# A change to a kernel

A Trainium2 kernel in Tile for eight cores. Each change is traced through the code before it is run; then its result is given, and at the end why.

## The inputs

From the reference program:

~~~python
kernel_name = 'mk_seq_preln_d1_jaxref_r8_a8c573'
_drawn_inputs = setup_float32
def setup_float32(seed: int=0):
    np.random.seed(seed)
    _w = jnp.asarray
    def _L0_attn_setup():
        import jax, jax.numpy as jnp
        import numpy as np
        B, T, E, H = (2, 256, 128, 16)
        D = E // H
        key = jax.random.key(0)
        k = jax.random.split(key, 6)
        return {'x': jax.random.normal(k[0], (B, T, E), dtype=jnp.float32), 'w_att_val': jax.random.normal(k[1], (H, D, D), dtype=jnp.float32) * (6.0 / D) ** 0.5, 'wv_w': jax.random.normal(k[2], (E, E), dtype=jnp.float32) * E ** (-0.5), 'wv_b': jnp.zeros((E,), dtype=jnp.float32), 'out_w': jax.random.normal(k[3], (E, E), dtype=jnp.float32) * E ** (-0.5), 'out_b': jnp.zeros((E,), dtype=jnp.float32)}
    _L0_attn_in = _L0_attn_setup()
    def _L0_ffn_setup():
        import jax, jax.numpy as jnp
        import numpy as np
        B, T, C, E, K, CAP, H = (8, 256, 128, 8, 2, 512, 512)
        key = jax.random.key(0)
        ks = jax.random.split(key, 6)
        s = 0.02
        return {'x': jax.random.normal(ks[0], (B, T, C), jnp.float32), 'rw1': s * jax.random.normal(ks[1], (C, H), jnp.float32), 'rb1': jnp.zeros((H,), jnp.float32), 'rw2': s * jax.random.normal(ks[2], (H, E), jnp.float32), 'rb2': jnp.zeros((E,), jnp.float32), 'ew1': s * jax.random.normal(ks[3], (E, C, H), jnp.float32), 'eb1': jnp.zeros((E, H), jnp.float32), 'ew2': s * jax.random.normal(ks[4], (E, H, C), jnp.float32), 'eb2': jnp.zeros((E, C), jnp.float32)}
    _L0_ffn_in = _L0_ffn_setup()
    _d = {'L0_attn_x': _L0_attn_in['x'], 'L0_attn_w_att_val': _L0_attn_in['w_att_val'], 'L0_attn_wv_w': _L0_attn_in['wv_w'], 'L0_attn_wv_b': _L0_attn_in['wv_b'], 'L0_attn_out_w': _L0_attn_in['out_w'], 'L0_attn_out_b': _L0_attn_in['out_b'], 'L0_ffn_rw1': _L0_ffn_in['rw1'], 'L0_ffn_rb1': _L0_ffn_in['rb1'], 'L0_ffn_rw2': _L0_ffn_in['rw2'], 'L0_ffn_rb2': _L0_ffn_in['rb2'], 'L0_ffn_ew1': _L0_ffn_in['ew1'], 'L0_ffn_eb1': _L0_ffn_in['eb1'], 'L0_ffn_ew2': _L0_ffn_in['ew2'], 'L0_ffn_eb2': _L0_ffn_in['eb2']}
    _x0 = _d['L0_attn_x']
    _d['L0_attn_x'] = jax.random.normal(jax.random.fold_in(jax.random.key(0), 1), (8, 512, 128), dtype=_x0.dtype)
    del _x0
    return _d
def setup_float32(seed=0):
    import zlib
    import numpy as np
    out = dict(_drawn_inputs(seed))
    spreads = {'L0_attn_wv_b': (0.0, 0.1),
     'L0_attn_out_b': (0.0, 0.1),
     'L0_ffn_rb1': (0.0, 0.1),
     'L0_ffn_rb2': (0.0, 0.1),
     'L0_ffn_eb1': (0.0, 0.757),
     'L0_ffn_eb2': (0.0, 0.1)}
    factors = {'L0_ffn_ew1': 2.693}
    for name, (base, spread) in spreads.items():
        noise = np.random.default_rng([zlib.crc32(name.encode()), seed]).standard_normal(out[name].shape)
        drawn = base * np.exp(spread * noise) if base else spread * noise
        out[name] = jnp.asarray(drawn.astype(out[name].dtype))
    for name, factor in factors.items():
        out[name] = (out[name] * factor).astype(out[name].dtype)
    return out
def setup_inputs():
    return {k: jnp.asarray(v).astype(jnp.bfloat16) for k, v in setup_float32(0).items()}
~~~

## The kernel

This version passes the check below.

~~~python
import numpy as np
import ml_dtypes
import concourse.bass as bass
import concourse.tile as tile
from concourse import mybir
from concourse.replica_groups import get_dma_mask_from_physical
from concourse.libnrt import CoreAddress, logical_to_physical_core_id
BF = mybir.dt.bfloat16
F32 = mybir.dt.float32
AF = mybir.ActivationFunctionType
OP = mybir.AluOpType
PSUM = bass.MemoryType.PSUM
def input_shard_spec():
    return {"L0_attn_x": (("core_a", "core_b", "hbm"), None, None)}
def kernel(tc, ins, outs):
    nc = tc.nc
    out = outs[0]
    x_d = ins["L0_attn_x"]
    NCH, NH, D, E, NE, HID = 4, 16, 8, 128, 8, 512
    cmat = np.zeros((128, 256), np.float32)
    cmat[:, 0:128] = np.eye(128)
    cmat[:, 128:256] = np.triu(np.ones((128, 128)), 1)
    cmat_d = nc.inline_tensor(cmat.astype(ml_dtypes.bfloat16), name="cmat")
    rk = np.zeros((8, 8, 128), np.float32)
    for p in range(8):
        rk[p, :p, :] = 1.0
    rk_d = nc.inline_tensor(rk, name="rankmask")
    with (
        tc.tile_pool(name="const", bufs=1) as cp,
        tc.tile_pool(name="pp", bufs=3) as pp,
        tc.tile_pool(name="wk", bufs=2) as wk,
        tc.tile_pool(name="sc", bufs=2, space=PSUM) as scp,
        tc.tile_pool(name="zp", bufs=2, space=PSUM) as zp,
        tc.tile_pool(name="mp", bufs=1, space=PSUM) as mp,
        tc.tile_pool(name="op", bufs=1, space=PSUM) as op_,
    ):
        xt = cp.tile([128, NCH, E], BF, name="xt")
        nc.sync.dma_start(out=xt[:], in_=x_d.rearrange("b (p c) e -> p (b c) e", c=NCH))
        cm = cp.tile([128, 256], BF, name="cm")
        nc.sync.dma_start(out=cm[:], in_=cmat_d[:])
        ident, tri = cm[:, 0:128], cm[:, 128:256]
        wbd = cp.tile([128, 4, 128], BF, name="wbd")
        nc.gpsimd.memset(wbd[:], 0.0)
        watt = ins["L0_attn_w_att_val"].rearrange("(g j) d e -> j d g e", j=4)
        for j in range(4):
            nc.sync.dma_start(out=wbd[32 * j:32 * j + 8, :, 32 * j:32 * j + 8], in_=watt[j])
        wvn = cp.tile([128, 128], BF, name="wvn")
        nc.sync.dma_start(out=wvn[:], in_=ins["L0_attn_wv_w"][:, :])
        won = cp.tile([128, 128], BF, name="won")
        nc.sync.dma_start(out=won[:], in_=ins["L0_attn_out_w"][:, :])
        wvb = cp.tile([128, 1], BF, name="wvb")
        nc.sync.dma_start(out=wvb[:], in_=ins["L0_attn_wv_b"].rearrange("(p o) -> p o", o=1))
        rows = cp.tile([1, 128 + 8], BF, name="rows")
        nc.sync.dma_start(out=rows[:, 0:128], in_=ins["L0_attn_out_b"].rearrange("(o e) -> o e", o=1))
        nc.sync.dma_start(out=rows[:, 128:136], in_=ins["L0_ffn_rb2"].rearrange("(o e) -> o e", o=1))
        outb, rb2 = rows[:, 0:128], rows[:, 128:136]
        wraw = cp.tile([128, 9, HID], BF, name="wraw")
        wlast = cp.tile([128, 9, HID], BF, name="wlast")
        w1 = cp.tile([128, 9, HID], BF, name="w1")
        w2 = cp.tile([128, NE, 4, E], BF, name="w2")
        rw2 = cp.tile([128, 4, NE], BF, name="rw2")
        b2b = cp.tile([128, NE, E], BF, name="b2b")
        rw1_d, ew1_d = ins["L0_ffn_rw1"], ins["L0_ffn_ew1"]
        nc.gpsimd.dma_start(out=wraw[:, 0, :], in_=rw1_d[:, :])
        nc.gpsimd.dma_start(out=wlast[:, 0, :], in_=rw1_d[127:128, :].broadcast_to([128, HID]))
        nc.gpsimd.dma_start(out=wraw[:, 1:9, :], in_=ew1_d.rearrange("e c h -> c e h"))
        nc.gpsimd.dma_start(
            out=wlast[:, 1:9, :],
            in_=ew1_d[:, 127:128, :].rearrange("e c h -> c e h").broadcast_to([128, NE, HID]),
        )
        nc.gpsimd.dma_start(out=rw2[:], in_=ins["L0_ffn_rw2"].rearrange("(j p) e -> p j e", p=128))
        nc.gpsimd.dma_start(out=w2[:], in_=ins["L0_ffn_ew2"].rearrange("e (j p) c -> p e j c", p=128))
        nc.gpsimd.dma_start(
            out=b2b[:],
            in_=ins["L0_ffn_eb2"].rearrange("(o e) c -> o e c", o=1).broadcast_to([128, NE, E]),
        )
        pid = nc.sync.partition_id()
        rmask = cp.tile([8, 128], F32, name="rmask")
        nc.sync.dma_start(out=rmask[:], in_=rk_d[bass.ds(pid, 1)].rearrange("o r m -> (o r) m"))
        cnt_sb = cp.tile([1, 8], F32, name="cnt_sb")
        cnt_all = cp.tile([8, 8], F32, name="cnt_all")
        mine = cp.tile([128, NCH, E], BF, name="mine")
        fin = cp.tile([128, 8, NCH * E], BF, name="fin")
        nc.vector.memset(fin[:].bitcast(mybir.dt.uint32), 0)
        ones_row = cp.tile([1, 128], BF, name="ones_row")
        nc.vector.memset(ones_row[:], 1.0)
        ones_col = cp.tile([128, 1], BF, name="ones_col")
        nc.vector.memset(ones_col[:], 1.0)
        eps = cp.tile([128, 1], F32, name="eps")
        nc.vector.memset(eps[:], 1e-5)
        groups = [list(range(8))]
        with tc.collective(replica_groups=groups, sems=2, shared_outs=[cnt_all[:], fin[:]]) as cc:
            s_cnt, s_fin = cc.sems
            xpad = cp.tile([128, NCH, NH, 32], BF, name="xpad")
            nc.gpsimd.memset(xpad[:].bitcast(mybir.dt.uint32), 0)
            nc.gpsimd.memset(xpad[:, :, :, 8:9], 1.0)
            st = wk.tile([128, NCH, 6], F32, name="st")
            mv = wk.tile([128, NCH, 2], F32, name="mv")
            for c in range(NCH):
                nc.vector.bn_stats(out=st[:, c, :], in_=xt[:, c, :])
            for c in range(NCH):
                nc.vector.bn_aggr(out=mv[:, c, :], in_=st[:, c, :])
            lnv = wk.tile([128, NCH], F32, name="lnv")
            rstd = wk.tile([128, NCH], F32, name="rstd")
            nc.scalar.preload_act_table_set("natural_log_exp_and_others")
            nc.scalar.activation(lnv[:], mv[:, :, 1], AF.Ln, bias=eps[:])
            nc.scalar.activation(rstd[:], lnv[:], AF.Exp, scale=-0.5)
            for c in range(NCH):
                nc.vector.tensor_scalar(
                    out=xpad[:, c, :, 0:8],
                    in0=xt[:, c, :].rearrange("p (h d) -> p h d", d=8),
                    scalar1=mv[:, c, 0:1], scalar2=rstd[:, c:c + 1],
                    op0=OP.subtract, op1=OP.mult,
                )
            xg = cp.tile([128, 4, 512], BF, name="xg")
            xw = cp.tile([128, 4, 512], BF, name="xw")
            scale = 1.0 / float(np.sqrt(8.0))
            def make_group(g):
                t = zp.tile([128, 512], BF, name="z")
                for c in range(NCH):
                    nc.tensor.transpose(t[:, 128 * c:128 * c + 128], xpad[:, c, 4 * g:4 * g + 4, :], ident)
                nc.vector.tensor_copy(out=xg[:, g, :], in_=t[:])
                t2 = zp.tile([128, 512], F32, name="z")
                nc.tensor.matmul(t2[:], lhsT=wbd[:, g, :], rhs=xg[:, g, :], start=True, stop=True)
                if g == 0:
                    nc.scalar.activation(xw[:, g, :], t2[:], AF.Copy, scale=scale)
                else:
                    nc.vector.tensor_scalar(out=xw[:, g, :], in0=t2[:], scalar1=scale, scalar2=None, op0=OP.mult)
            wvT = cp.tile([128, 128], BF, name="wvT")
            woT = cp.tile([128, 128], BF, name="woT")
            xT = cp.tile([128, 512], BF, name="xT")
            vaug = cp.tile([128, NCH, NH, 9], BF, name="vaug")
            xres = cp.tile([128, NCH, E], F32, name="xres")
            nc.gpsimd.memset(vaug[:, :, :, 8:9], 1.0)
            make_group(0)
            t = zp.tile([128, 256], BF, name="z")
            nc.tensor.transpose(t[:, 0:128], wvn[:], ident)
            nc.tensor.transpose(t[:, 128:256], won[:], ident)
            nc.vector.tensor_copy(out=wvT[:], in_=t[:, 0:128])
            nc.vector.tensor_copy(out=woT[:], in_=t[:, 128:256])
            t = zp.tile([128, 512], BF, name="z")
            xn = cp.tile([128, NCH, 128], BF, name="xn")
            nc.gpsimd.tensor_copy(out=xn[:].rearrange("p c (h d) -> p (c h) d", d=8), in_=xpad[:, :, :, 0:8].rearrange("p c h d -> p (c h) d"))
            for c in range(NCH):
                nc.tensor.transpose(t[:, 128 * c:128 * c + 128], xn[:, c, :], ident)
            nc.vector.tensor_copy(out=xT[:], in_=t[:])
            t = zp.tile([128, NCH, NH, 8], F32, name="z")
            for c in range(NCH):
                nc.tensor.matmul(t[:, c, :, :], lhsT=xT[:, 128 * c:128 * c + 128], rhs=wvT[:], start=True, stop=True)
            nc.vector.tensor_copy(out=vaug[:, :, :, 0:8], in_=t[:])
            for g in range(1, 4):
                make_group(g)
            t = zp.tile([128, 128], F32, name="z")
            nc.tensor.matmul(t[:], lhsT=wvb[:].broadcast_to([128, 128]), rhs=woT[:], start=True, stop=False)
            nc.tensor.matmul(t[:], lhsT=ones_row[:], rhs=outb, start=False, stop=True)
            cb = cp.tile([128, 128], F32, name="cb")
            nc.vector.tensor_copy(out=cb[:], in_=t[:])
            for c in range(NCH):
                nc.gpsimd.tensor_tensor(out=xres[:, c, :], in0=xt[:, c, :], in1=cb[:], op=OP.add)
            for i in range(9):
                nc.gpsimd.tensor_tensor(out=w1[:, i, :], in0=wraw[:, i, :], in1=wlast[:, i, :], op=OP.subtract)
            nc.gpsimd.dma_start(out=w1[127:128, 0, :], in_=ins["L0_ffn_rb1"].rearrange("(o h) -> o h", o=1))
            nc.gpsimd.dma_start(out=w1[127:128, 1:9, :], in_=ins["L0_ffn_eb1"].rearrange("(o e) h -> o e h", o=1))
            x1 = cp.tile([128, NCH, E], F32, name="x1")
            x2T = cp.tile([128, NCH, 128], BF, name="x2T")
            yall = cp.tile([128, NCH, NE, E], BF, name="yall")
            mask = cp.tile([128, NCH, NE], BF, name="mask")
            gate = cp.tile([128, NCH, NE], F32, name="gate")
            x2 = [cp.tile([128, 128], BF, name=f"x2_{i}") for i in range(2)]
            for i in range(2):
                nc.gpsimd.memset(x2[i][:, 127:128], 1.0)
            ops_ = {}
            def scores(c, u):
                g, q = divmod(u, 2)
                ps = scp.tile([128, 2, 4, 128], F32, name="s")
                for s in range(4):
                    for jj in range(2):
                        r0 = 32 * (2 * q + jj)
                        nc.tensor.matmul(
                            ps[:, jj, s, :],
                            lhsT=xg[r0:r0 + 9, g, 128 * s:128 * s + 128],
                            rhs=xw[r0:r0 + 9, g, 128 * c:128 * c + 128],
                            start=True, stop=True,
                        )
                pt = pp.tile([128, 2, 4, 128], BF, name="p")
                nc.scalar.activation(pt[:], ps[:], AF.Exp)
                return pt
            def pv(c, u, pt):
                if u == 0:
                    ops_[c] = op_.tile([128, NH, 9], F32, name="o")
                for jj in range(2):
                    h = 2 * u + jj
                    for s in range(4):
                        nc.tensor.matmul(
                            ops_[c][:, h, :], lhsT=pt[:, jj, s, :], rhs=vaug[:, s, h, :],
                            start=(s == 0), stop=(s == 3),
                        )
            def post(c):
                o = ops_[c]
                rz = wk.tile([128, NH, 1], F32, name="rz")
                nc.vector.reciprocal(out=rz[:], in_=o[:, :, 8:9])
                on = wk.tile([128, NH, 8], BF, name="on")
                nc.vector.tensor_tensor(out=on[:], in0=o[:, :, 0:8], in1=rz[:].broadcast_to([128, NH, 8]), op=OP.mult)
                t = zp.tile([128, 128], BF, name="z")
                nc.tensor.transpose(t[:], on[:].rearrange("p h d -> p (h d)"), ident)
                oT = wk.tile([128, 128], BF, name="oT")
                nc.vector.tensor_copy(out=oT[:], in_=t[:])
                t = zp.tile([128, 128], F32, name="z")
                nc.tensor.matmul(t[:], lhsT=oT[:], rhs=woT[:], start=True, stop=True)
                nc.vector.tensor_tensor(out=x1[:, c, :], in0=t[:], in1=xres[:, c, :], op=OP.add)
                st2 = wk.tile([128, 6], F32, name="st2")
                mv2 = wk.tile([128, 2], F32, name="mv2")
                nc.vector.bn_stats(out=st2[:], in_=x1[:, c, :])
                nc.vector.bn_aggr(out=mv2[:], in_=st2[:])
                l2 = wk.tile([128, 1], F32, name="l2")
                r2 = wk.tile([128, 1], F32, name="r2")
                nc.scalar.activation(l2[:], mv2[:, 1:2], AF.Ln, bias=eps[:])
                nc.scalar.activation(r2[:], l2[:], AF.Exp, scale=-0.5)
                xx = x2[c % 2]
                nc.vector.tensor_scalar(
                    out=xx[:, 0:127], in0=x1[:, c, 0:127], scalar1=mv2[:, 0:1], scalar2=r2[:],
                    op0=OP.subtract, op1=OP.mult,
                )
                t = zp.tile([128, 128], BF, name="z")
                nc.tensor.transpose(t[:], xx[:], ident)
                nc.vector.tensor_copy(out=x2T[:, c, :], in_=t[:])
                z = zp.tile([128, 4, 128], F32, name="z")
                for j in range(4):
                    nc.tensor.matmul(z[:, j, :], lhsT=w1[:, 0, 128 * j:128 * j + 128], rhs=x2T[:, c, :], start=True, stop=True)
                hr = wk.tile([128, 4, 128], BF, name="hr")
                nc.vector.tensor_scalar(out=hr[:], in0=z[:], scalar1=0.0, scalar2=None, op0=OP.max)
                lg = zp.tile([128, 8], F32, name="z")
                for j in range(4):
                    nc.tensor.matmul(lg[:], lhsT=hr[:, j, :], rhs=rw2[:, j, :], start=(j == 0), stop=False)
                nc.tensor.matmul(lg[:], lhsT=ones_row[:], rhs=rb2, start=False, stop=True)
                ls = wk.tile([128, 8], F32, name="ls")
                nc.vector.tensor_copy(out=ls[:], in_=lg[:])
                mx = wk.tile([128, 8], F32, name="mx")
                nc.vector.max(out=mx[:], in_=ls[:])
                nc.vector.tensor_scalar(out=mask[:, c, :], in0=ls[:], scalar1=mx[:, 1:2], scalar2=None, op0=OP.is_ge)
                ng = wk.tile([128, 1], F32, name="ng")
                nc.vector.tensor_scalar(out=ng[:], in0=mx[:, 0:1], scalar1=-1.0, scalar2=None, op0=OP.mult)
                ex = wk.tile([128, 8], F32, name="ex")
                nc.scalar.activation(ex[:], ls[:], AF.Exp, bias=ng[:])
                eg = wk.tile([128, 8], F32, name="eg")
                sm = wk.tile([128, 1], F32, name="sm")
                nc.vector.scalar_tensor_tensor(
                    out=eg[:], in0=ls[:], scalar=mx[:, 1:2], in1=ex[:], op0=OP.is_ge, op1=OP.mult, accum_out=sm[:],
                )
                rs = wk.tile([128, 1], F32, name="rs")
                nc.vector.reciprocal(out=rs[:], in_=sm[:])
                nc.vector.tensor_scalar(out=gate[:, c, :], in0=eg[:], scalar1=rs[:], scalar2=None, op0=OP.mult)
            ys = {}
            def ffn(c, e, tail):
                z = zp.tile([128, 4, 128], F32, name="z")
                for j in range(4):
                    nc.tensor.matmul(z[:, j, :], lhsT=w1[:, 1 + e, 128 * j:128 * j + 128], rhs=x2T[:, c, :], start=True, stop=True)
                hh = pp.tile([128, 4, 128], BF, name="h")
                if tail and e % 2 == 0:
                    nc.scalar.activation(hh[:], z[:], AF.Relu)
                else:
                    nc.vector.tensor_scalar(out=hh[:], in0=z[:], scalar1=0.0, scalar2=None, op0=OP.max)
                if e % 4 == 0:
                    ys[c] = mp.tile([128, 4, E], F32, name="m")
                for j in range(4):
                    nc.tensor.matmul(ys[c][:, e % 4, :], lhsT=hh[:, j, :], rhs=w2[:, e, j, :], start=(j == 0), stop=(j == 3))
                if e % 4 == 3:
                    nc.vector.tensor_tensor(out=yall[:, c, e - 3:e + 1, :], in0=ys[c][:], in1=b2b[:, e - 3:e + 1, :], op=OP.add)
            prev = None
            for c in range(NCH):
                for u in range(8):
                    pt = scores(c, u)
                    if prev is not None:
                        pv(*prev)
                        if prev[1] == 7:
                            post(prev[0])
                    prev = (c, u, pt)
                    k = 8 * c + u - 11
                    if 0 <= k:
                        ffn(k // 8, k % 8, False)
            pv(*prev)
            post(3)
            cps = zp.tile([1, 8], F32, name="z")
            for c in range(NCH):
                nc.tensor.matmul(cps[:], lhsT=ones_col[:], rhs=mask[:, c, :], start=(c == 0), stop=(c == 3))
            nc.vector.tensor_copy(out=cnt_sb[:], in_=cps[:])
            inc = cc.remote_dma_broadcast_einops(cnt_all[:], cnt_sb[:], remote_sem=s_cnt, repeat="R p c -> S (R p) c")
            cc.wait_inc(s_cnt, inc, acquire=[cnt_all[:]])
            for k in range(21, 32):
                ffn(k // 8, k % 8, True)
            po = op_.tile([128, NCH, NE], F32, name="o")
            for cq in range(NCH):
                nc.tensor.matmul(
                    po[:], lhsT=tri, rhs=mask[:, cq:cq + 1, :].broadcast_to([128, NCH, NE]), start=(cq == 0), stop=False,
                )
            for cq in range(NCH):
                for c in range(cq + 1, NCH):
                    nc.tensor.matmul(po[:, c, :], lhsT=ident, rhs=mask[:, cq, :], start=False, stop=False)
            for c in range(NCH):
                nc.tensor.matmul(po[:, c, :], lhsT=rmask[:], rhs=cnt_all[:], start=False, stop=(c == 3))
            gk = wk.tile([128, NCH, NE], F32, name="gk")
            nc.vector.scalar_tensor_tensor(out=gk[:], in0=po[:], scalar=512.0, in1=gate[:], op0=OP.is_lt, op1=OP.mult)
            for c in range(NCH):
                acc = wk.tile([128, E], F32, name="acc")
                nc.vector.scalar_tensor_tensor(
                    out=acc[:], in0=yall[:, c, 0, :], scalar=gk[:, c, 0:1], in1=x1[:, c, :], op0=OP.mult, op1=OP.add)
                for e in range(1, NE):
                    last = e == NE - 1
                    nxt = mine[:, c, :] if last else wk.tile([128, E], F32, name="acc")[:]
                    nc.vector.scalar_tensor_tensor(
                        out=nxt, in0=yall[:, c, e, :], scalar=gk[:, c, e:e + 1], in1=acc[:] if e == 1 else cur,
                        op0=OP.mult, op1=OP.add)
                    cur = nxt
            for arm in tc.SwitchCoreId([mybir.EngineType.Pool], n=128):
                r = arm.logical % 8
                if r == 0:
                    total = 0
                    for q in range(1, 8):
                        sender = logical_to_physical_core_id(arm.logical + q, 0)
                        total += bin(get_dma_mask_from_physical(sender, arm.pa.phys)).count("1")
                    cc.wait_inc(s_fin, total, acquire=[fin[:]])
                else:
                    tgt = CoreAddress.from_physical(logical_to_physical_core_id(arm.logical - r, 0))
                    tp = logical_to_physical_core_id(arm.logical - r, 0)
                    cc.remote_dma(
                        fin[:, r, :], mine[:].rearrange("p c e -> p (c e)"), remote_sem=s_fin,
                        pid=tgt.pnc, routing_id=tgt.rid,
                        dma_engine_mask=get_dma_mask_from_physical(arm.pa.phys, tp),
                    )
            ov = out.rearrange("b (p c) e -> p b (c e)", c=NCH)
            nc.sync.dma_start(out=ov[:, 0, :], in_=mine[:].rearrange("p c e -> p (c e)"))
            nc.sync.dma_start(out=ov[:, 1:8, :], in_=fin[:, 1:8, :])
~~~

## The check

Each version is built for the chip and then run in the instruction-level simulator with its race detector on. The run must end, and the outputs must be finite and agree with the reference within bounds. A version can fail by a data race, a semaphore race, a deadlock, NaN or inf, wrong values, a read of memory that it has not written, or a refusal by the build. The simulator fills memory that was never written with NaN and refuses most reads of bytes that still belong to an earlier tile. Tile gives a tile its slot at its first write; tiles of one tag take their slots in the order in which the code first writes them, while other ready work may be reordered; a deadlock over slots is found when the kernel is built.

## Change 1, to the kernel above

~~~diff
--- before.py
+++ after.py
@@ -25,75 +25,83 @@
     for p in range(8):
         rk[p, :p, :] = 1.0
     rk_d = nc.inline_tensor(rk, name="rankmask")
+    SCALE = 1.0 / float(np.sqrt(8.0))
+    groups = [list(range(8))]
     with (
         tc.tile_pool(name="const", bufs=1) as cp,
-        tc.tile_pool(name="pp", bufs=3) as pp,
+        tc.tile_pool(name="pp", bufs=6) as pp,
+        tc.tile_pool(name="hp", bufs=4) as hp,
         tc.tile_pool(name="wk", bufs=2) as wk,
-        tc.tile_pool(name="sc", bufs=2, space=PSUM) as scp,
-        tc.tile_pool(name="zp", bufs=2, space=PSUM) as zp,
+        tc.tile_pool(name="sc", bufs=5, space=PSUM) as scp,
+        tc.tile_pool(name="zp", bufs=1, space=PSUM) as zp,
         tc.tile_pool(name="mp", bufs=1, space=PSUM) as mp,
         tc.tile_pool(name="op", bufs=1, space=PSUM) as op_,
     ):
         xt = cp.tile([128, NCH, E], BF, name="xt")
-        nc.sync.dma_start(out=xt[:], in_=x_d.rearrange("b (p c) e -> p (b c) e", c=NCH))
         cm = cp.tile([128, 256], BF, name="cm")
-        nc.sync.dma_start(out=cm[:], in_=cmat_d[:])
-        ident, tri = cm[:, 0:128], cm[:, 128:256]
         wbd = cp.tile([128, 4, 128], BF, name="wbd")
-        nc.gpsimd.memset(wbd[:], 0.0)
-        watt = ins["L0_attn_w_att_val"].rearrange("(g j) d e -> j d g e", j=4)
-        for j in range(4):
-            nc.sync.dma_start(out=wbd[32 * j:32 * j + 8, :, 32 * j:32 * j + 8], in_=watt[j])
         wvn = cp.tile([128, 128], BF, name="wvn")
-        nc.sync.dma_start(out=wvn[:], in_=ins["L0_attn_wv_w"][:, :])
         won = cp.tile([128, 128], BF, name="won")
-        nc.sync.dma_start(out=won[:], in_=ins["L0_attn_out_w"][:, :])
         wvb = cp.tile([128, 1], BF, name="wvb")
-        nc.sync.dma_start(out=wvb[:], in_=ins["L0_attn_wv_b"].rearrange("(p o) -> p o", o=1))
-        rows = cp.tile([1, 128 + 8], BF, name="rows")
-        nc.sync.dma_start(out=rows[:, 0:128], in_=ins["L0_attn_out_b"].rearrange("(o e) -> o e", o=1))
-        nc.sync.dma_start(out=rows[:, 128:136], in_=ins["L0_ffn_rb2"].rearrange("(o e) -> o e", o=1))
-        outb, rb2 = rows[:, 0:128], rows[:, 128:136]
+        outb = cp.tile([1, 128], BF, name="outb")
+        rb2b = cp.tile([128, NE], BF, name="rb2b")
         wraw = cp.tile([128, 9, HID], BF, name="wraw")
         wlast = cp.tile([128, 9, HID], BF, name="wlast")
         w1 = cp.tile([128, 9, HID], BF, name="w1")
         w2 = cp.tile([128, NE, 4, E], BF, name="w2")
         rw2 = cp.tile([128, 4, NE], BF, name="rw2")
         b2b = cp.tile([128, NE, E], BF, name="b2b")
+        rmask = cp.tile([8, 128], F32, name="rmask")
+        ident, tri = cm[:, 0:128], cm[:, 128:256]
         rw1_d, ew1_d = ins["L0_ffn_rw1"], ins["L0_ffn_ew1"]
-        nc.gpsimd.dma_start(out=wraw[:, 0, :], in_=rw1_d[:, :])
-        nc.gpsimd.dma_start(out=wlast[:, 0, :], in_=rw1_d[127:128, :].broadcast_to([128, HID]))
-        nc.gpsimd.dma_start(out=wraw[:, 1:9, :], in_=ew1_d.rearrange("e c h -> c e h"))
-        nc.gpsimd.dma_start(
+        xpad = cp.tile([128, NCH, NH, 32], BF, name="xpad")
+        nc.gpsimd.memset(wbd[:].bitcast(mybir.dt.uint32), 0)
+        nc.gpsimd.memset(xpad[:].bitcast(mybir.dt.uint32), 0)
+        nc.gpsimd.memset(xpad[:, :, :, 8:9], 1.0)
+        nc.sync.dma_start(out=xt[:], in_=x_d.rearrange("b (p c) e -> p (b c) e", c=NCH))
+        nc.scalar.dma_start(out=cm[:], in_=cmat_d[:])
+        nc.scalar.dma_start(out=wvn[:], in_=ins["L0_attn_wv_w"][:, :])
+        watt = ins["L0_attn_w_att_val"].rearrange("(g j) d e -> j d g e", j=4)
+        for j in range(4):
+            nc.sync.dma_start(out=wbd[32 * j:32 * j + 8, :, 32 * j:32 * j + 8], in_=watt[j])
+        nc.sync.dma_start(out=won[:], in_=ins["L0_attn_out_w"][:, :])
+        nc.sync.dma_start(out=wvb[:], in_=ins["L0_attn_wv_b"].rearrange("(p o) -> p o", o=1))
+        nc.sync.dma_start(out=outb[:], in_=ins["L0_attn_out_b"].rearrange("(o e) -> o e", o=1))
+        nc.sync.dma_start(out=wraw[:, 0, :], in_=rw1_d[:, :])
+        nc.sync.dma_start(out=wlast[:, 0, :], in_=rw1_d[127:128, :].broadcast_to([128, HID]))
+        nc.sync.dma_start(out=wraw[:, 1:9, :], in_=ew1_d.rearrange("e c h -> c e h"))
+        nc.sync.dma_start(
             out=wlast[:, 1:9, :],
             in_=ew1_d[:, 127:128, :].rearrange("e c h -> c e h").broadcast_to([128, NE, HID]),
         )
-        nc.gpsimd.dma_start(out=rw2[:], in_=ins["L0_ffn_rw2"].rearrange("(j p) e -> p j e", p=128))
-        nc.gpsimd.dma_start(out=w2[:], in_=ins["L0_ffn_ew2"].rearrange("e (j p) c -> p e j c", p=128))
-        nc.gpsimd.dma_start(
+        nc.sync.dma_start(out=rw2[:], in_=ins["L0_ffn_rw2"].rearrange("(j p) e -> p j e", p=128))
+        nc.sync.dma_start(
+            out=rb2b[:], in_=ins["L0_ffn_rb2"].rearrange("(o e) -> o e", o=1).broadcast_to([128, NE]))
+        nc.sync.dma_start(out=w2[:], in_=ins["L0_ffn_ew2"].rearrange("e (j p) c -> p e j c", p=128))
+        nc.sync.dma_start(
             out=b2b[:],
             in_=ins["L0_ffn_eb2"].rearrange("(o e) c -> o e c", o=1).broadcast_to([128, NE, E]),
         )
         pid = nc.sync.partition_id()
-        rmask = cp.tile([8, 128], F32, name="rmask")
         nc.sync.dma_start(out=rmask[:], in_=rk_d[bass.ds(pid, 1)].rearrange("o r m -> (o r) m"))
         cnt_sb = cp.tile([1, 8], F32, name="cnt_sb")
         cnt_all = cp.tile([8, 8], F32, name="cnt_all")
         mine = cp.tile([128, NCH, E], BF, name="mine")
         fin = cp.tile([128, 8, NCH * E], BF, name="fin")
-        nc.vector.memset(fin[:].bitcast(mybir.dt.uint32), 0)
         ones_row = cp.tile([1, 128], BF, name="ones_row")
+        ones_col = cp.tile([128, 1], BF, name="ones_col")
+        eps = cp.tile([128, 1], F32, name="eps")
+        vaug = cp.tile([128, NCH, NH, 9], BF, name="vaug")
+        x2 = [cp.tile([128, 128], BF, name=f"x2_{i}") for i in range(2)]
+        nc.vector.memset(eps[:], 1e-5)
         nc.vector.memset(ones_row[:], 1.0)
-        ones_col = cp.tile([128, 1], BF, name="ones_col")
         nc.vector.memset(ones_col[:], 1.0)
-        eps = cp.tile([128, 1], F32, name="eps")
-        nc.vector.memset(eps[:], 1e-5)
-        groups = [list(range(8))]
-        with tc.collective(replica_groups=groups, sems=2, shared_outs=[cnt_all[:], fin[:]]) as cc:
+        nc.gpsimd.memset(vaug[:, :, :, 8:9], 1.0)
+        for i in range(2):
+            nc.gpsimd.memset(x2[i][:, 127:128], 1.0)
+        nc.scalar.preload_act_table_set("natural_log_exp_and_others")
+        with tc.collective(replica_groups=groups, sems=2, shared_outs=[cnt_all[:], fin[:]]) as cc, tc.manual_schedule():
             s_cnt, s_fin = cc.sems
-            xpad = cp.tile([128, NCH, NH, 32], BF, name="xpad")
-            nc.gpsimd.memset(xpad[:].bitcast(mybir.dt.uint32), 0)
-            nc.gpsimd.memset(xpad[:, :, :, 8:9], 1.0)
             st = wk.tile([128, NCH, 6], F32, name="st")
             mv = wk.tile([128, NCH, 2], F32, name="mv")
             for c in range(NCH):
@@ -102,116 +110,92 @@
                 nc.vector.bn_aggr(out=mv[:, c, :], in_=st[:, c, :])
             lnv = wk.tile([128, NCH], F32, name="lnv")
             rstd = wk.tile([128, NCH], F32, name="rstd")
-            nc.scalar.preload_act_table_set("natural_log_exp_and_others")
             nc.scalar.activation(lnv[:], mv[:, :, 1], AF.Ln, bias=eps[:])
             nc.scalar.activation(rstd[:], lnv[:], AF.Exp, scale=-0.5)
+            xn = cp.tile([128, NCH, E], BF, name="xn")
             for c in range(NCH):
                 nc.vector.tensor_scalar(
-                    out=xpad[:, c, :, 0:8],
-                    in0=xt[:, c, :].rearrange("p (h d) -> p h d", d=8),
-                    scalar1=mv[:, c, 0:1], scalar2=rstd[:, c:c + 1],
+                    out=xpad[:, c, :, 0:8], in0=xt[:, c, :].rearrange("p (h d) -> p h d", d=8),
+                    scalar1=mv[:, c, 0:1], scalar2=rstd[:, c:c + 1], op0=OP.subtract, op1=OP.mult,
+                )
+                nc.gpsimd.tensor_scalar(
+                    out=xn[:, c, :], in0=xt[:, c, :], scalar1=mv[:, c, 0:1], scalar2=rstd[:, c:c + 1],
                     op0=OP.subtract, op1=OP.mult,
                 )
+            nc.gpsimd.memset(fin[:].bitcast(mybir.dt.uint32), 0)
             xg = cp.tile([128, 4, 512], BF, name="xg")
             xw = cp.tile([128, 4, 512], BF, name="xw")
-            scale = 1.0 / float(np.sqrt(8.0))
-            def make_group(g):
-                t = zp.tile([128, 512], BF, name="z")
-                for c in range(NCH):
-                    nc.tensor.transpose(t[:, 128 * c:128 * c + 128], xpad[:, c, 4 * g:4 * g + 4, :], ident)
-                nc.vector.tensor_copy(out=xg[:, g, :], in_=t[:])
-                t2 = zp.tile([128, 512], F32, name="z")
-                nc.tensor.matmul(t2[:], lhsT=wbd[:, g, :], rhs=xg[:, g, :], start=True, stop=True)
-                if g == 0:
-                    nc.scalar.activation(xw[:, g, :], t2[:], AF.Copy, scale=scale)
-                else:
-                    nc.vector.tensor_scalar(out=xw[:, g, :], in0=t2[:], scalar1=scale, scalar2=None, op0=OP.mult)
             wvT = cp.tile([128, 128], BF, name="wvT")
             woT = cp.tile([128, 128], BF, name="woT")
             xT = cp.tile([128, 512], BF, name="xT")
-            vaug = cp.tile([128, NCH, NH, 9], BF, name="vaug")
             xres = cp.tile([128, NCH, E], F32, name="xres")
-            nc.gpsimd.memset(vaug[:, :, :, 8:9], 1.0)
-            make_group(0)
-            t = zp.tile([128, 256], BF, name="z")
-            nc.tensor.transpose(t[:, 0:128], wvn[:], ident)
-            nc.tensor.transpose(t[:, 128:256], won[:], ident)
-            nc.vector.tensor_copy(out=wvT[:], in_=t[:, 0:128])
-            nc.vector.tensor_copy(out=woT[:], in_=t[:, 128:256])
-            t = zp.tile([128, 512], BF, name="z")
-            xn = cp.tile([128, NCH, 128], BF, name="xn")
-            nc.gpsimd.tensor_copy(out=xn[:].rearrange("p c (h d) -> p (c h) d", d=8), in_=xpad[:, :, :, 0:8].rearrange("p c h d -> p (c h) d"))
-            for c in range(NCH):
-                nc.tensor.transpose(t[:, 128 * c:128 * c + 128], xn[:, c, :], ident)
-            nc.vector.tensor_copy(out=xT[:], in_=t[:])
-            t = zp.tile([128, NCH, NH, 8], F32, name="z")
-            for c in range(NCH):
-                nc.tensor.matmul(t[:, c, :, :], lhsT=xT[:, 128 * c:128 * c + 128], rhs=wvT[:], start=True, stop=True)
-            nc.vector.tensor_copy(out=vaug[:, :, :, 0:8], in_=t[:])
-            for g in range(1, 4):
-                make_group(g)
-            t = zp.tile([128, 128], F32, name="z")
-            nc.tensor.matmul(t[:], lhsT=wvb[:].broadcast_to([128, 128]), rhs=woT[:], start=True, stop=False)
-            nc.tensor.matmul(t[:], lhsT=ones_row[:], rhs=outb, start=False, stop=True)
             cb = cp.tile([128, 128], F32, name="cb")
-            nc.vector.tensor_copy(out=cb[:], in_=t[:])
-            for c in range(NCH):
-                nc.gpsimd.tensor_tensor(out=xres[:, c, :], in0=xt[:, c, :], in1=cb[:], op=OP.add)
-            for i in range(9):
-                nc.gpsimd.tensor_tensor(out=w1[:, i, :], in0=wraw[:, i, :], in1=wlast[:, i, :], op=OP.subtract)
-            nc.gpsimd.dma_start(out=w1[127:128, 0, :], in_=ins["L0_ffn_rb1"].rearrange("(o h) -> o h", o=1))
-            nc.gpsimd.dma_start(out=w1[127:128, 1:9, :], in_=ins["L0_ffn_eb1"].rearrange("(o e) h -> o e h", o=1))
             x1 = cp.tile([128, NCH, E], F32, name="x1")
             x2T = cp.tile([128, NCH, 128], BF, name="x2T")
             yall = cp.tile([128, NCH, NE, E], BF, name="yall")
             mask = cp.tile([128, NCH, NE], BF, name="mask")
             gate = cp.tile([128, NCH, NE], F32, name="gate")
-            x2 = [cp.tile([128, 128], BF, name=f"x2_{i}") for i in range(2)]
-            for i in range(2):
-                nc.gpsimd.memset(x2[i][:, 127:128], 1.0)
-            ops_ = {}
-            def scores(c, u):
-                g, q = divmod(u, 2)
-                ps = scp.tile([128, 2, 4, 128], F32, name="s")
+            ob = op_.tile([128, 512], F32, name="o")
+            o_r = ob[:, 0:144].rearrange("p (h d) -> p h d", d=9)
+            hop_a = ob[:, 144:208].bitcast(BF)
+            hop_b = ob[:, 256:384]
+            hop_c = ob[:, 384:392]
+            def group_t(g, pool, name):
+                t = pool.tile([128, 512], BF, name=name)
+                for c in range(NCH):
+                    nc.tensor.transpose(t[:, 128 * c:128 * c + 128], xpad[:, c, 4 * g:4 * g + 4, :], ident)
+                nc.vector.tensor_copy(out=xg[:, g, :], in_=t[:])
+            def xw_chunk(c, g0, pool, name, act):
+                n = 4 - g0 if g0 else (1 if c == 0 else 4)
+                t = pool.tile([128, 4, 128], F32, name=name)
+                for g in range(g0, g0 + n):
+                    nc.tensor.matmul(
+                        t[:, g, :], lhsT=wbd[:, g, :], rhs=xg[:, g, 128 * c:128 * c + 128], start=True, stop=True)
+                gs, cs = slice(g0, g0 + n), slice(128 * c, 128 * c + 128)
+                if act:
+                    nc.scalar.activation(xw[:, gs, cs], t[:, gs, :], AF.Copy)
+                else:
+                    nc.vector.tensor_copy(out=xw[:, gs, cs], in_=t[:, gs, :])
+            pss, pts = {}, {}
+            def burst(p):
+                c, g = divmod(p, 4)
+                for j in range(4):
+                    pss[4 * p + j] = scp.tile([128, 4, 128], F32, name="s")
+                for js in ((0, 0), (1, 0), (2, 0), (0, 1), (1, 1), (2, 1), (0, 2), (1, 2), (2, 2), (3, 0),
+                           (0, 3), (1, 3), (2, 3), (3, 1), (3, 2), (3, 3)):
+                    j, s = js
+                    nc.tensor.matmul(
+                        pss[4 * p + j][:, s, :],
+                        lhsT=xg[32 * j:32 * j + 32, g, 128 * s:128 * s + 128],
+                        rhs=xw[32 * j:32 * j + 32, g, 128 * c:128 * c + 128],
+                        start=True, stop=True,
+                    )
+            def expo(m):
+                pt = pts[m] = pp.tile([128, 4, 128], BF, name="p")
+                nc.scalar.activation(pt[:], pss.pop(m)[:], AF.Exp, scale=SCALE)
+            def pv(m):
+                h = m % 16
+                pt = pts.pop(m)
                 for s in range(4):
-                    for jj in range(2):
-                        r0 = 32 * (2 * q + jj)
-                        nc.tensor.matmul(
-                            ps[:, jj, s, :],
-                            lhsT=xg[r0:r0 + 9, g, 128 * s:128 * s + 128],
-                            rhs=xw[r0:r0 + 9, g, 128 * c:128 * c + 128],
-                            start=True, stop=True,
-                        )
-                pt = pp.tile([128, 2, 4, 128], BF, name="p")
-                nc.scalar.activation(pt[:], ps[:], AF.Exp)
-                return pt
-            def pv(c, u, pt):
-                if u == 0:
-                    ops_[c] = op_.tile([128, NH, 9], F32, name="o")
-                for jj in range(2):
-                    h = 2 * u + jj
-                    for s in range(4):
-                        nc.tensor.matmul(
-                            ops_[c][:, h, :], lhsT=pt[:, jj, s, :], rhs=vaug[:, s, h, :],
-                            start=(s == 0), stop=(s == 3),
-                        )
+                    nc.tensor.matmul(
+                        o_r[:, h, :], lhsT=pt[:, s, :], rhs=vaug[:, s, h, :], start=(s == 0), stop=(s == 3))
             def post(c):
-                o = ops_[c]
                 rz = wk.tile([128, NH, 1], F32, name="rz")
-                nc.vector.reciprocal(out=rz[:], in_=o[:, :, 8:9])
+                nc.vector.reciprocal(out=rz[:], in_=o_r[:, :, 8:9])
                 on = wk.tile([128, NH, 8], BF, name="on")
-                nc.vector.tensor_tensor(out=on[:], in0=o[:, :, 0:8], in1=rz[:].broadcast_to([128, NH, 8]), op=OP.mult)
-                t = zp.tile([128, 128], BF, name="z")
-                nc.tensor.transpose(t[:], on[:].rearrange("p h d -> p (h d)"), ident)
+                nc.vector.tensor_tensor(out=on[:], in0=o_r[:, :, 0:8], in1=rz[:].broadcast_to([128, NH, 8]), op=OP.mult)
+                yield
+                nc.tensor.transpose(hop_a, on[:].rearrange("p h d -> p (h d)"), ident)
                 oT = wk.tile([128, 128], BF, name="oT")
-                nc.vector.tensor_copy(out=oT[:], in_=t[:])
-                t = zp.tile([128, 128], F32, name="z")
-                nc.tensor.matmul(t[:], lhsT=oT[:], rhs=woT[:], start=True, stop=True)
-                nc.vector.tensor_tensor(out=x1[:, c, :], in0=t[:], in1=xres[:, c, :], op=OP.add)
+                nc.vector.tensor_copy(out=oT[:], in_=hop_a)
+                yield
+                nc.tensor.matmul(hop_b, lhsT=oT[:], rhs=woT[:], start=True, stop=True)
+                nc.vector.tensor_tensor(out=x1[:, c, :], in0=hop_b, in1=xres[:, c, :], op=OP.add)
                 st2 = wk.tile([128, 6], F32, name="st2")
                 mv2 = wk.tile([128, 2], F32, name="mv2")
                 nc.vector.bn_stats(out=st2[:], in_=x1[:, c, :])
                 nc.vector.bn_aggr(out=mv2[:], in_=st2[:])
+                yield
                 l2 = wk.tile([128, 1], F32, name="l2")
                 r2 = wk.tile([128, 1], F32, name="r2")
                 nc.scalar.activation(l2[:], mv2[:, 1:2], AF.Ln, bias=eps[:])
@@ -221,27 +205,28 @@
                     out=xx[:, 0:127], in0=x1[:, c, 0:127], scalar1=mv2[:, 0:1], scalar2=r2[:],
                     op0=OP.subtract, op1=OP.mult,
                 )
-                t = zp.tile([128, 128], BF, name="z")
-                nc.tensor.transpose(t[:], xx[:], ident)
-                nc.vector.tensor_copy(out=x2T[:, c, :], in_=t[:])
-                z = zp.tile([128, 4, 128], F32, name="z")
+                yield
+                nc.tensor.transpose(hop_a, xx[:], ident)
+                nc.vector.tensor_copy(out=x2T[:, c, :], in_=hop_a)
+                yield
+                z = scp.tile([128, 4, 128], F32, name="s") if c == 3 else zp.tile([128, 4, 128], F32, name="z")
                 for j in range(4):
                     nc.tensor.matmul(z[:, j, :], lhsT=w1[:, 0, 128 * j:128 * j + 128], rhs=x2T[:, c, :], start=True, stop=True)
                 hr = wk.tile([128, 4, 128], BF, name="hr")
                 nc.vector.tensor_scalar(out=hr[:], in0=z[:], scalar1=0.0, scalar2=None, op0=OP.max)
-                lg = zp.tile([128, 8], F32, name="z")
-                for j in range(4):
-                    nc.tensor.matmul(lg[:], lhsT=hr[:, j, :], rhs=rw2[:, j, :], start=(j == 0), stop=False)
-                nc.tensor.matmul(lg[:], lhsT=ones_row[:], rhs=rb2, start=False, stop=True)
+                yield
+                for j in range(4):
+                    nc.tensor.matmul(hop_c, lhsT=hr[:, j, :], rhs=rw2[:, j, :], start=(j == 0), stop=(j == 3))
                 ls = wk.tile([128, 8], F32, name="ls")
-                nc.vector.tensor_copy(out=ls[:], in_=lg[:])
+                nc.vector.tensor_tensor(out=ls[:], in0=hop_c, in1=rb2b[:], op=OP.add)
                 mx = wk.tile([128, 8], F32, name="mx")
                 nc.vector.max(out=mx[:], in_=ls[:])
                 nc.vector.tensor_scalar(out=mask[:, c, :], in0=ls[:], scalar1=mx[:, 1:2], scalar2=None, op0=OP.is_ge)
-                ng = wk.tile([128, 1], F32, name="ng")
-                nc.vector.tensor_scalar(out=ng[:], in0=mx[:, 0:1], scalar1=-1.0, scalar2=None, op0=OP.mult)
+                df = wk.tile([128, 8], F32, name="df")
+                nc.gpsimd.tensor_scalar(out=df[:], in0=ls[:], scalar1=mx[:, 0:1], scalar2=None, op0=OP.subtract)
+                yield
                 ex = wk.tile([128, 8], F32, name="ex")
-                nc.scalar.activation(ex[:], ls[:], AF.Exp, bias=ng[:])
+                nc.scalar.activation(ex[:], df[:], AF.Exp)
                 eg = wk.tile([128, 8], F32, name="eg")
                 sm = wk.tile([128, 1], F32, name="sm")
                 nc.vector.scalar_tensor_tensor(
@@ -249,49 +234,121 @@
                 )
                 rs = wk.tile([128, 1], F32, name="rs")
                 nc.vector.reciprocal(out=rs[:], in_=sm[:])
-                nc.vector.tensor_scalar(out=gate[:, c, :], in0=eg[:], scalar1=rs[:], scalar2=None, op0=OP.mult)
-            ys = {}
-            def ffn(c, e, tail):
-                z = zp.tile([128, 4, 128], F32, name="z")
+                nc.gpsimd.tensor_scalar(out=gate[:, c, :], in0=eg[:], scalar1=rs[:], scalar2=None, op0=OP.mult)
+            hhs, ys = {}, {}
+            def l1(i, pool, name, act):
+                c, e = divmod(i, 8)
+                z = pool.tile([128, 4, 128], F32, name=name)
                 for j in range(4):
                     nc.tensor.matmul(z[:, j, :], lhsT=w1[:, 1 + e, 128 * j:128 * j + 128], rhs=x2T[:, c, :], start=True, stop=True)
-                hh = pp.tile([128, 4, 128], BF, name="h")
-                if tail and e % 2 == 0:
+                hh = hhs[i] = hp.tile([128, 4, 128], BF, name="h")
+                if act:
                     nc.scalar.activation(hh[:], z[:], AF.Relu)
                 else:
                     nc.vector.tensor_scalar(out=hh[:], in0=z[:], scalar1=0.0, scalar2=None, op0=OP.max)
+            def l2(i, pool, name):
+                c, e = divmod(i, 8)
                 if e % 4 == 0:
-                    ys[c] = mp.tile([128, 4, E], F32, name="m")
+                    ys[c] = pool.tile([128, 4, E], F32, name=name)
+                hh = hhs.pop(i)
                 for j in range(4):
                     nc.tensor.matmul(ys[c][:, e % 4, :], lhsT=hh[:, j, :], rhs=w2[:, e, j, :], start=(j == 0), stop=(j == 3))
                 if e % 4 == 3:
                     nc.vector.tensor_tensor(out=yall[:, c, e - 3:e + 1, :], in0=ys[c][:], in1=b2b[:, e - 3:e + 1, :], op=OP.add)
-            prev = None
-            for c in range(NCH):
-                for u in range(8):
-                    pt = scores(c, u)
-                    if prev is not None:
-                        pv(*prev)
-                        if prev[1] == 7:
-                            post(prev[0])
-                    prev = (c, u, pt)
-                    k = 8 * c + u - 11
-                    if 0 <= k:
-                        ffn(k // 8, k % 8, False)
-            pv(*prev)
-            post(3)
-            cps = zp.tile([1, 8], F32, name="z")
-            for c in range(NCH):
-                nc.tensor.matmul(cps[:], lhsT=ones_col[:], rhs=mask[:, c, :], start=(c == 0), stop=(c == 3))
-            nc.vector.tensor_copy(out=cnt_sb[:], in_=cps[:])
+            group_t(0, scp, "s")
+            xw_chunk(0, 0, scp, "s", True)
+            group_t(1, mp, "m")
+            burst(0)
+            expo(0)
+            t = zp.tile([128, 512], BF, name="z")
+            for c in range(NCH):
+                nc.tensor.transpose(t[:, 128 * c:128 * c + 128], xn[:, c, :], ident)
+            nc.vector.tensor_copy(out=xT[:], in_=t[:])
+            t = mp.tile([128, 256], BF, name="m")
+            nc.tensor.transpose(t[:, 0:128], wvn[:], ident)
+            nc.tensor.transpose(t[:, 128:256], won[:], ident)
+            nc.vector.tensor_copy(out=wvT[:], in_=t[:, 0:128])
+            nc.vector.tensor_copy(out=woT[:], in_=t[:, 128:256])
+            group_t(2, zp, "z")
+            group_t(3, mp, "m")
+            xw_chunk(0, 1, zp, "z", False)
+            t = mp.tile([128, NCH, NH, 8], F32, name="m")
+            for c in range(NCH):
+                nc.tensor.matmul(t[:, c, :, :], lhsT=xT[:, 128 * c:128 * c + 128], rhs=wvT[:], start=True, stop=True)
+            nc.vector.tensor_copy(out=vaug[:, :, :, 0:8], in_=t[:])
+            nc.gpsimd.tensor_tensor(out=w1[:, 0, :], in0=wraw[:, 0, :], in1=wlast[:, 0, :], op=OP.subtract)
+            nc.sync.dma_start(out=w1[127:128, 0, :], in_=ins["L0_ffn_rb1"].rearrange("(o h) -> o h", o=1))
+            for i in range(1, 9):
+                nc.gpsimd.tensor_tensor(out=w1[:, i, :], in0=wraw[:, i, :], in1=wlast[:, i, :], op=OP.subtract)
+            nc.sync.dma_start(out=w1[127:128, 1:9, :], in_=ins["L0_ffn_eb1"].rearrange("(o e) h -> o e h", o=1))
+            def setup_res():
+                nc.tensor.matmul(hop_b, lhsT=wvb[:].broadcast_to([128, 128]), rhs=woT[:], start=True, stop=False)
+                nc.tensor.matmul(hop_b, lhsT=ones_row[:], rhs=outb[:], start=False, stop=True)
+                nc.vector.tensor_copy(out=cb[:], in_=hop_b)
+                for c in range(NCH):
+                    nc.gpsimd.tensor_tensor(out=xres[:, c, :], in0=xt[:, c, :], in1=cb[:], op=OP.add)
+            HOPS = (2, 3, 6, 8, 9, 12, 14)
+            gens = {}
+            n1 = n2 = 0
+            done1 = {}
+            for m in range(64):
+                for c in list(gens):
+                    if m - (16 * c + 15) in HOPS:
+                        next(gens[c], None)
+                if m + 1 < 64:
+                    expo(m + 1)
+                pv(m)
+                if m % 16 == 15:
+                    gens[m // 16] = post(m // 16)
+                    next(gens[m // 16])
+                if m % 4 == 1 and m // 4 + 1 < 16:
+                    burst(m // 4 + 1)
+                if m == 4:
+                    setup_res()
+                if m in (6, 8, 10):
+                    xw_chunk(m // 2 - 2, 0, zp, "z", False)
+                if n2 < n1 and done1[n2] <= m:
+                    l2(n2, mp, "m")
+                    n2 += 1
+                if m >= 25 and m % 8 in (0, 3, 6) and m % 16 != 8 and 16 * (n1 // 8 + 1) + 9 <= m:
+                    l1(n1, zp, "z", False)
+                    done1[n1] = m + 3
+                    n1 += 1
+            gen = gens[3]
+            ybank = [0]
+            def unit(act):
+                nonlocal n1, n2
+                if n1 < 32:
+                    l1(n1, scp, "s", act)
+                    n1 += 1
+                while n2 < n1 - 2 or (n1 == 32 and n2 < 32):
+                    if n2 % 4 == 0:
+                        ybank[0] ^= 1
+                    l2(n2, *((mp, "m") if ybank[0] else (zp, "z")))
+                    n2 += 1
+                    if n2 >= n1 - 1 and n1 < 32:
+                        break
+            for hop in range(7):
+                next(gen, None)
+                for _ in range(2 if hop in (0, 1, 2) else 1):
+                    if n1 < 24:
+                        unit(hop != 4)
+            while n1 < 24:
+                unit(True)
+            for _ in gen:
+                pass
+            cps = ob[0:1, 400:408]
+            for c in range(NCH):
+                nc.tensor.matmul(cps, lhsT=ones_col[:], rhs=mask[:, c, :], start=(c == 0), stop=(c == 3))
+            nc.vector.tensor_copy(out=cnt_sb[:], in_=cps)
             inc = cc.remote_dma_broadcast_einops(cnt_all[:], cnt_sb[:], remote_sem=s_cnt, repeat="R p c -> S (R p) c")
             cc.wait_inc(s_cnt, inc, acquire=[cnt_all[:]])
-            for k in range(21, 32):
-                ffn(k // 8, k % 8, True)
-            po = op_.tile([128, NCH, NE], F32, name="o")
+            while n1 < 32:
+                unit(n1 % 2 == 0)
+            po = ob[:, 0:32].rearrange("p (c e) -> p c e", e=8)
             for cq in range(NCH):
                 nc.tensor.matmul(
-                    po[:], lhsT=tri, rhs=mask[:, cq:cq + 1, :].broadcast_to([128, NCH, NE]), start=(cq == 0), stop=False,
+                    po, lhsT=tri, rhs=mask[:, cq:cq + 1, :].broadcast_to([128, NCH, NE]), start=(cq == 0), stop=False,
                 )
             for cq in range(NCH):
                 for c in range(cq + 1, NCH):
@@ -299,7 +356,7 @@
             for c in range(NCH):
                 nc.tensor.matmul(po[:, c, :], lhsT=rmask[:], rhs=cnt_all[:], start=False, stop=(c == 3))
             gk = wk.tile([128, NCH, NE], F32, name="gk")
-            nc.vector.scalar_tensor_tensor(out=gk[:], in0=po[:], scalar=512.0, in1=gate[:], op0=OP.is_lt, op1=OP.mult)
+            nc.vector.scalar_tensor_tensor(out=gk[:], in0=po, scalar=512.0, in1=gate[:], op0=OP.is_lt, op1=OP.mult)
             for c in range(NCH):
                 acc = wk.tile([128, E], F32, name="acc")
                 nc.vector.scalar_tensor_tensor(
~~~

### Trace

1. The hunks in order.
 - Pools: `pp` 3→6 bufs, new `hp` with 4, `sc` 2→5, `zp` 2→1. `mp` and `op` stay at 1.
 - Loads: weight DMAs move from gpsimd to sync, and `cm` and `wvn` from sync to scalar. `rows` is split into `outb` and a broadcast `rb2b`. `xpad`, `vaug` and `x2` constants are set earlier.
 - `tc.manual_schedule()` is entered with the collective.
 - `xn` is now computed by `nc.gpsimd.tensor_scalar`, and the `fin` memset moves to Pool inside the collective.
 - `ob`, one PSUM bank, holds `o_r`, `hop_a`, `hop_b`, `hop_c`, and later `cps` and `po`.
 - `scores` becomes `burst` and `expo`; `post` becomes a generator; `ffn` splits into `l1` and `l2`.
 - A 64-trip loop and a tail using `unit` replace the old loop; `po` is a view of `ob`.

2. PSUM space. An `s` tile is [128,4,128] fp32, 2048 bytes, one bank. The total is 5+1+1+1 = 8 banks, the whole of PSUM. In SBUF, `p` is 1 KiB × 6 and `h` 1 KiB × 4, against 2 KiB × 3 and 1 KiB × 3 before: growth of about 1 KiB. Space closes.

3. Does `burst` block for ever with five `s` slots? At m=1 the order is `expo(2)`, `pv(1)`, `burst(1)`. Score tiles 0, 1 and 2 have had their last read issued, tile 3 is live, and four new tiles make five. Middle trip, m=29: `expo(30)` precedes `burst(8)`; tile 31 is live plus 32..35, five again. Last burst, m=57: `expo(58)` is issued, tile 59 is live plus 60..63. Each slot wait is on an exponential earlier in program order, and that exponential needs only the previous burst. `expo(4p)` runs at m=4p-1, after `burst(p)` at m=4p-3. No cycle.

4. `pp`: `expo(m+1)` is issued before `pv(m)`, so two `p` tiles are live of six. Closed.

5. Do row tiles share a bank in `burst`? The Trainium skill's PSUM page warns that TensorE writes from different row tiles into one bank × quadrant collide. `pss[4 * p + j][:, s, :]` gives each j its own tile, and a bank returns to another j only after ACT's read. Start partitions 0, 32, 64, 96 are legal.

6. Are rows 9..31 of each 32-row operand defined? `xpad` is zeroed over all 32 columns, then column 8 is set to 1 and 0:8 written, so `xg` holds zeros there. `wbd` is zeroed outside its 8×8 blocks, so `xw` rows 8..31 are zero. The extra rows add zero. The score scale moves to `scale=SCALE` in `expo`; the product is the same apart from one bf16 rounding.

7. `xw_chunk` coverage. (0,0) gives n=1, group 0. (0,1) gives n=3, groups 1..3, reading only `t[:, 1:4, :]`, which it wrote. At m=6, 8, 10 the chunk is 1, 2, 3 with n=4. `burst(4)`, first with c=1, is at m=13. Every operand precedes its reader.

8. Does sharing `ob` break an accumulation? A `start=True` clears bits over the whole bank on the written quadrants, so the question is whether a group is open when another starts. `pv` emits s=0..3 together, `hop_c` its four together, `setup_res` its pair together, and transposes are single. The generator yields only outside a group. TensorE matmuls complete in program order, and the manual schedule is taken to keep the written order. `po` starts once over 32 columns, then adds; nothing else enters `ob` before `gk`. Columns 0:144, 144:208, 256:384, 384:392 and 400:408 are disjoint. `hop_a` is 64 words = 128 bf16 starting at byte 576, with aligned pairs. Engine crossings in the bank are reads and writes of one tile, which Tile serializes by bank.

9. `post` hops. The generator has seven yields: one `next` at creation, seven hops. For c=0: m=15, then 17, 18, 21, 23, 24, 27, 29. `x2T` is written at 23 and the generator ends at 29, before `post(1)` at 31. `xres` comes from m=4, before m=18. The first `l1` needs m>=25; chunk 1 needs 41 (x2T at 39), chunk 2 needs 57 (x2T at 55).

10. `l1`/`l2` counts. `l1` falls on m = 27, 30, 32, 35, 38, 43, 46, 48, 51, 54, 59, 62, so n1=12. `l2` falls on 30, 33, 35, 38, 41, 46, 49, 51, 54, 57, 62, so n2=11. `ys` for 0..3 ends at m=38 and the next `m` tile starts at 41; the second ends at 51 and the third starts at 54. At most two `h` tiles are live. `zp` is evacuated within the call each time, including the post's z at m=24, 40, 56.

11. Tail. First unit: `l1(12)`, no `l2`. Second: `l1(13)`, then `l2(11)`, still into the open `mp` tile. Three `h` tiles are live of four. `l2(12)` flips `ybank` to 1 and takes `mp`, freed by `l2(11)`'s add; `l2(16)` takes `zp`, where nothing else is live since `post(3)` uses `scp`. 20, 24, 28 alternate after the preceding add. Ten hop units bring n1 to 22, two more to 24, all on x2T chunks 1 and 2. Chunk 3 begins at 24, after the generator ends. At n1=32 the loop drains n2 to 32. No slot cycle, and every `yall` slice is written.

12. Engine legality. Pool inputs are `xt`, `ls`, `eg`, `wraw`, `wlast`, `cb`: all SBUF. The pointer scalars `mv` and `rstd` are both fp32. DVE `ls` has one PSUM input. HWDGE loads neither cast nor accumulate. `outb[:]` and `rb2b` are written before use. In `post`, `l2` is a local tile and does not touch the function.

13. Is Pool or sync stuck? Pool order is xn, fin memset, nine w1 subtractions, xres at m=4. Subtractions wait for DMAs issued earlier on sync; the two bias DMAs follow the subtractions they overwrite. xres waits for `setup_res`, which needs none of Pool's later work.

14. Can a peer's `fin` write meet the memset now inside the collective? When the ready signal is sent relative to that memset is not printed. The code itself gives a chain. Core 0's memset precedes its w1 subtractions on Pool, which is strict FIFO per Q7 core; w1 feeds logits, mask, `cnt_sb`, and the count broadcast. A sender's `mine` depends on `gk`, which reads `cnt_all` after `cc.wait_inc(s_cnt, inc, ...)` for all counts, core 0's included. So the write follows the memset through dependencies that carry semaphores. A builder that objects to a local write of a shared output there cannot be excluded.

15. Collective waits: each core broadcasts counts before waiting, and no later unit feeds the broadcast. `s_fin` totals and senders are unchanged.

16. Values: `df = ls - mx0`, then Exp, equals the old biased Exp. `rb2b` is added in fp32. Masks, counts and ranks keep their formulas.

17. Forecast: no fault found. The riskiest access is the `fin` memset inside the collective, closed by `rhs=cnt_all[:]` feeding `gk` and hence `mine`. The tightest resource is the five `s` slots, closed by `expo(m + 1)` preceding `burst`. The version should pass, with residual doubt over builder behaviour not printed.

Verdict before the run: it passes the check (chance of passing: 77 in 100).

### Result

The version passed the check.

## Why change 1 passed

A near version deadlocked:

~~~text
concourse.bass_interp.DeadlockException: Deadlock detected!
Tile z_1374 (needed by I-1375, InstMatmult from kernel.py::214) is waiting for a slot of tag 'z' (without tag= or offset=, a tile's tag is its name) of pool 'zp' (bufs=1); all of that tag's slots are held by z_1369.
If the tiles on a line above must be live at the same time, raise bufs= for their tag or give some of them another tag.
Core 0, ins I-1376, InstMatmult from kernel.py::214 deadlocked waiting for instruction I-1375, InstMatmult from kernel.py::214 to start in instruction I-1376
[cut]
~~~

From that version to this one:

~~~diff
--- before.py
+++ after.py
@@ -210,5 +210,5 @@
                 nc.vector.tensor_copy(out=x2T[:, c, :], in_=hop_a)
                 yield
-                z = zp.tile([128, 4, 128], F32, name="z")
+                z = scp.tile([128, 4, 128], F32, name="s") if c == 3 else zp.tile([128, 4, 128], F32, name="z")
                 for j in range(4):
                     nc.tensor.matmul(z[:, j, :], lhsT=w1[:, 0, 128 * j:128 * j + 128], rhs=x2T[:, c, :], start=True, stop=True)
~~~

The weak place is the single `z` slot in the tail. Once `n1 < 24` units interleave with the hops of `gen`, `l2(16)` opens `ys[2]` in `zp`: `ybank[0] ^= 1` gives `(mp, "m")` at n2=12 and `(zp, "z")` at n2=16. That tile stays held until the add at `e % 4 == 3`, which is `l2(19)`.

Counting from n1=12, n2=11: the tail's hops emit 2, 2, 2, 1 units, so after the fourth hop n1=19 and n2=17. `l2(16)` has run and `l2(19)` has not. The fifth `next(gen, None)` then emits the router layer of `post(3)`. There `z = scp.tile([128, 4, 128], F32, name="s") if c == 3 else zp.tile(...)` takes an `s` slot, whose holders are evacuated inside their own `l1`.

The near version took `zp.tile` there for c=3 too. Its message says a `z` tile needed by a matmul of line 214, by the diff's numbering the router layer's, waits while all slots of the tag (bufs=1) are held by `z_1369`. The message gives only an id for the holder, but by the printed code `ys[2]` is the only `z` tile still open there. The release needs `l2(19)`, written after the blocked matmul on TensorE's queue under `tc.manual_schedule()`. The rule comes from the message: tiles live together need separate slots.

The trace in hindsight. The deciding statement is in step 11, and it is true, though thinly argued: "`l2(16)` takes `zp`, where nothing else is live since `post(3)` uses `scp`". It names the protecting line without running the hop at which `ys[2]` is open, and without checking that no `z` request falls there.

Step 11 also says "Ten hop units bring n1 to 22, two more to 24". The hops call `unit` 2+2+2+1+1+1+1 = 10 times, 12 to 22, so this recounts right. Step 17 calls the five `s` slots the tightest resource; the near version shows that the single `z` slot was tighter.

Step 3's "tile 31 is live" and the counts of step 10 recount right. Step 8 rested on an assumption, "the manual schedule is taken to keep the written order"; step 14 left the ready signal's time unprinted. The pass settles the doubt that the builder would object to the memset; it settles nothing about the chip.

To carry over. When a one-slot PSUM tag is shared by an accumulator held over several calls and by short-lived tiles, list under a fixed schedule every request for that tag between the accumulator's first write and its evacuation.
